# A change to a kernel

A Trainium2 kernel in raw Bass. Each change is traced through the code before it is run; then its result is given, and at the end why.

## The inputs

From the reference program:

~~~python
kernel_name = 'mk_vit_tower_d1_tok_img1024_r4_3ddd13'
~~~

The reference program's inputs, by name, type and shape:

~~~text
x: float32 [16, 3, 256, 256]
L0_tok_scharr: float32 [2, 1, 3, 3]
L0_attn_gamma: float32 [256]
L0_attn_beta: float32 [256]
L0_attn_LR: float32 [64]
L0_attn_LI: float32 [64]
L0_attn_CR: float32 [256, 64]
L0_attn_CI: float32 [256, 64]
L0_attn_D: float32 [256]
L0_ffn_w_gate: float32 [1024, 256]
L0_ffn_w_up: float32 [1024, 256]
L0_ffn_w_down: float32 [256, 1024]
~~~

## The kernel

This version passes the check below. Parts that the changes do not touch are left out, as marked.

~~~python
import math
from contextlib import ExitStack
from itertools import islice
import concourse.bass as bass
import numpy as np
from concourse import mybir
def build_vit_block(nc, x, scharr, gamma, beta, lam_re, lam_im, c_re, c_im, d_skip, w_gate, w_up, w_down, out):
    fp32, fp16, bf16, i32 = mybir.dt.float32, mybir.dt.float16, mybir.dt.bfloat16, mybir.dt.int32
    ALU, ACT, AX = mybir.AluOpType, mybir.ActivationFunctionType, mybir.AxisListType
    B, CH, L, H = x.shape
    P = 128
    S2 = L // P
# ... lines 13 to 15 left out
    IC = INNER // P
    HI = INNER // 2
    assert 2 * N == P and S2 == 2 and KC == 2 and CH == 3
# ... lines 19 to 27 left out
    KS = 4096.0
    UG = 4
    NU = B // 2 * S2
    NUG = NU // UG
# ... lines 32 to 38 stand in the diff
    PIECES = (4, 4, 4, 5, 5, 4, 3, 0)
    PRE = 4
    FINE = 16
    LN2_HI = 0.693359375
# ... lines 43 to 49 left out
    filters = nc.dram_tensor("filters", (H, P + L, 2), fp16, kind="Internal").ap()
    seam_rows = nc.dram_tensor("seam_rows", (S2, B, H), fp32, kind="Internal").ap()
    ctx = ExitStack()
    with ctx:
        def sb(name, shape, dt):
            return ctx.enter_context(nc.sbuf_tensor(name, shape, dt))
        def sem(name):
            return ctx.enter_context(nc.semaphore(name))
        psum = ctx.enter_context(nc.psum_tensor("psum", [P, 8, 512], fp32))
        bank = [psum[:, i, :] for i in range(8)]
        h = sb("h", [P, NT, H], fp32)
        zhi = sb("zhi", [P, NT, H], fp16)
        zlo = sb("zlo", [P, NT, H], fp16)
# ... lines 63 to 69 stand in the diff
        raw0 = sb("raw0", [P, IC * H], fp32)
# ... lines 71 to 80 stand in the diff
        pq = sb("pq", [P, 2, INNER], fp16)
        tern = (pq[:, :, :].rearrange("p a n -> p (a n)").bitcast(bf16),
                img[:, 2 * WN:5 * WN // 2].bitcast(bf16), img[:, 5 * WN // 2:3 * WN].bitcast(bf16))
        pT = mixed[:, 0:INNER].bitcast(bf16).rearrange("p (a o t) -> p a o t", a=2, o=IC)
        ysb = mixed[:, INNER:INNER + 2 * H].rearrange("p (a n) -> p a n", a=2)
        xq = mixed[:, INNER + 2 * H:INNER + 3 * H].bitcast(fp16).rearrange("p (a n) -> p a n", a=2)
        xT = mixed[:, INNER + 3 * H:INNER + 4 * H].bitcast(bf16).rearrange("p (a k t) -> p a k t", a=2, k=KC)
        ident32 = sb("ident32", [P, P], fp32)
        ident16 = sb("ident16", [P, P], fp16)
# ... lines 90 to 98 stand in the diff
        winv = sb("winv", [P, 3], fp32)
        wq = sb("wq", [P, 3], fp32)
        sm = sb("sm", [P, 36], fp32)
        smi = sb("smi", [P, 2], i32)
        F = sb("F", [P, 14, 2 * FINE], fp32)
        FI = sb("FI", [P, 2 * FINE], i32)
        work = toe[:, :, :, :, :].rearrange("p q c l e -> p (q c l e)").bitcast(fp32)
        basis, basis_sum, basis_tmp = (work[:, i * L:(i + 1) * L] for i in range(3))
        ge = work[0:2 * B, 18 * L:18 * L + 3 * (H + 2)].rearrange("p (y w) -> p y w", y=3)
        he = work[0:2 * B, 22 * L:24 * L].rearrange("p (o w) -> p o w", o=2)
        seam_x = work[0:2 * B, 8 * L:8 * L + CH * 3 * H].rearrange("p (c w) -> p c w", c=CH)
# ... lines 110 to 114 left out
        beta_b = sb("beta_b", [P, H], fp32)
        d_b = sb("d_b", [P, H], fp32)
        kpair = sb("kpair", [P, KC, P + L, 2], fp16)
        bias = sb("bias", [P, S2, H], fp32)
# ... lines 119 to 125 stand in the diff
        fam = sb("fam", [P, GT], fp32)
        fr = sb("fr", [P, 5, GT], fp32)
        fri = sb("fri", [P, GT], i32)
        xsc = sb("xsc", [P, NT], fp32)
        gsc = sb("gsc", [P, 3, NT], fp32)
# ... lines 131 to 144 left out
        s_patch = [sem(f"s_patch{i}") for i in range(S2 * NUG)]
# ... lines 146 to 154 left out
        s_ccTs = sem("s_ccTs")
# ... lines 156 to 165 left out
        s_kd = sem("s_kd")
        s_bias = sem("s_bias")
        s_red = sem("s_red")
        s_gray = sem("s_gray")
# ... lines 170 to 175 stand in the diff
        s_st = sem("s_st")
        s_nr = sem("s_nr")
        s_z = sem("s_z")
        s_zhi = sem("s_zhi")
        s_zlo = sem("s_zlo")
        s_flip = sem("s_flip")
        s_fhi = sem("s_fhi")
        s_flo = sem("s_flo")
        s_hb = sem("s_hb")
        s_toe = [sem(f"s_toe{i}") for i in range(TS)]
        s_conv = sem("s_conv")
# ... lines 187 to 214 left out
        class Chain:
            def __init__(self, eng, s, per_round, rnd):
                self.eng, self.s, self.per, self.rnd, self.n = eng, s, per_round, rnd, 0
            def step(self, ins):
                self.n += 1
                ins.then_inc(self.s, 1)
                self.eng.wait_ge(self.s, self.per * self.rnd + self.n)
            def end(self):
                assert self.n == self.per, (self.n, self.per)
        def from_start(g, c, lag):
            return not isinstance(g, int) or GT * g + c >= lag
        def moment_steps(stats, mean, v, t, factor, shift):
            me, se, mo, so = (stats[:, :, i] for i in (1, 2, 4, 5))
            nc.vector.tensor_tensor(v, se, so, op=ALU.add)
            yield nc.vector.tensor_tensor(t, me, mo, op=ALU.add)
            nc.vector.tensor_scalar(mean, t, 0.5, None, ALU.mult)
            nc.vector.tensor_scalar(v, v, factor / H, shift, ALU.mult, ALU.add)
            yield nc.vector.scalar_tensor_tensor(out=t, in0=t, scalar=-0.5, in1=me, op0=ALU.mult, op1=ALU.add)
            yield nc.vector.tensor_tensor(t, t, t, op=ALU.mult)
            yield nc.vector.scalar_tensor_tensor(out=v, in0=t, scalar=factor, in1=v, op0=ALU.mult, op1=ALU.add)
        def rsqrt_steps(v, y, yi, t):
            yield nc.vector.tensor_scalar(yi, v.bitcast(i32), -0.5, 1597463007.0, ALU.mult, ALU.add)
            src = yi.bitcast(fp32)
            for _ in range(3):
                yield nc.vector.tensor_tensor(t, src, src, op=ALU.mult)
                yield nc.vector.scalar_tensor_tensor(out=t, in0=t, scalar=-0.5, in1=v, op0=ALU.mult, op1=ALU.mult)
                yield nc.vector.scalar_tensor_tensor(out=y, in0=t, scalar=1.5, in1=src, op0=ALU.add, op1=ALU.mult)
                src = y
# ... lines 243 to 248 stand in the diff
        def cen_slots(r, i, count):
# ... lines 250 to 255 stand in the diff
            weights = (w_gate, w_up, w_down)
            def load_unit(u):
                if u >= UG:
                    sp.wait_ge(s_gray, u - UG + 1)
                sp.dma_start(img_u[:, u % UG].rearrange("p b c w -> p (b c) w"), view[u // 2, u % 2]).then_inc(s_img[u % UG], 16)
            def load_seam():
                for r in range(2):
                    sp.dma_start(seam_x[B * r:B * r + B, :, :],
                                 x[:, :, P - 2 + r:P + 1 + r, :].rearrange("b c y w -> b c (y w)")).then_inc(s_seamx, 16)
            def load_small():
                for half in (0, N):
                    sp.dma_start(sm[half:half + N, 0:1], lam_re.rearrange("(n a) -> n a", a=1)).then_inc(s_small, 16)
                    sp.dma_start(sm[half:half + N, 1:2], lam_im.rearrange("(n a) -> n a", a=1)).then_inc(s_small, 16)
                sp.dma_start(cc[:, :, 0, :], c_re.rearrange("(k p) n -> p k n", p=P)).then_inc(s_small, 16)
                sp.dma_start(cc[:, :, 1, :], c_im.rearrange("(k p) n -> p k n", p=P)).then_inc(s_small, 16)
                for k in range(KC):
                    for i, vec in enumerate((gamma, d_skip)):
                        sp.dma_start(gd[:, i, k:k + 1], vec[k * P:(k + 1) * P].rearrange("(p a) -> p a", a=1)).then_inc(s_small, 16)
                sp.dma_start(beta_b[:, :], beta.rearrange("(a n) -> a n", a=1).broadcast_to((P, H))).then_inc(s_small, 16)
                sp.dma_start(d_b[:, :], d_skip.rearrange("(a n) -> a n", a=1).broadcast_to((P, H))).then_inc(s_small, 16)
            def load_weights(i):
                if i:
                    sp.wait_ge(s_gray, NU)
                dst = raw[i].rearrange("p (o n) -> p o n", n=weights[i].shape[1])
                sp.dma_start(dst, weights[i].rearrange("(o p) n -> p o n", p=P)).then_inc(s_raw[i], 16)
            def patch(g, s):
                sp.wait_ge(s_h, UG * g + 3 + s)
# ... lines 283 to 292 stand in the diff
            load_unit(1)
            load_small()
            for u in range(2, NU):
                load_unit(u)
                if u == 6:
                    sp.wait_ge(s_seam, 1)
                    sp.dma_start(seam_rows.rearrange("s b w -> (s b) w"), he[:, 0, :]).then_inc(s_seamd, 16)
                    sp.wait_ge(s_seamd, 16)
                if u >= UG and u % UG == UG - 1:
                    for s in range(S2):
                        patch(u // UG - 1, s)
                if u == 8:
                    load_weights(0)
            sp.wait_ge(s_kpair, 1)
# ... lines 307 to 327 stand in the diff
                sp.dma_start(out[b, s * P:(s + 1) * P, :], h[:, n, :]).then_inc(s_store, 16)
            sp.wait_ge(s_store, 16 * NT)
        @block.gpsimd
        def _(pool):
            G = nc.gpsimd
            for m in (shift, identb, ident32, ident16, flip):
                pool.memset(m[:, :, :] if m is shift else m[:, :], 0.0).then_inc(s_fill, 1)
            pool.wait_ge(s_fill, 5)
            for dy in range(3):
                pool.affine_select(out=shift[:, dy, :], in_=shift[:, dy, :], compare_op=ALU.not_equal, fill=BS / 2,
                                   base=1 - dy, pattern=[[-1, P]], channel_multiplier=1).then_inc(s_sel, 1)
            pool.memset(gparts[:, :, :, :, :], 0.0).then_inc(s_fill, 1)
# ... lines 340 to 347 left out
            pool.affine_select(out=flip[:, :], in_=flip[:, :], compare_op=ALU.not_equal, fill=1.0, base=1 - P,
                               pattern=[[1, P]], channel_multiplier=1).then_inc(s_sel, 1)
            link = Chain(pool, s_p, 0, 0).step
            def ts(dst, src, a, b, op0, op1=ALU.bypass):
                link(pool.tensor_scalar(dst, src, a, b, op0=op0, op1=op1))
# ... lines 353 to 383 left out
            def modes():
# ... lines 385 to 411 left out
                tt(gr, t2, t1, ALU.subtract)
# ... lines 413 to 415 left out
                yield
# ... lines 417 to 421 left out
                tt(hr, t2, t1, ALU.subtract)
# ... lines 423 to 425 left out
                yield
# ... lines 427 to 430 left out
                tt(ft[:, 0:FINE], ta, tb, ALU.subtract)
                ts(ta, ci, hr, None, ALU.mult)
                ts(tb, cr, hi, None, ALU.mult)
                pool.tensor_tensor(ft[:, FINE:], ta, tb, op=ALU.add).then_inc(s_modes, 1)
                yield
            def edge_sum(u):
# ... lines 437 to 442 stand in the diff
                    if m >= UG:
                        pool.wait_ge(s_flip, m - UG + 1)
                    _, s, q, _ = pair_at(m)
                    pool.tensor_tensor(znat[:, 1, s, q:q + 2, :], z32[:, s, q:q + 2, :], znat[:, 0, s, q:q + 2, :],
                                       op=ALU.subtract).then_inc(s_zlo, 1)
# ... lines 448 to 459 stand in the diff
            pool.wait_ge(s_bias, 1)
            with pool.Fori(0, NG) as r:
                ch = bass.ds(CG * r, CG)
                for s in range(S2):
                    t = slice(B * s, B * s + B)
                    pool.tensor_tensor(h[:, t, ch], h[:, t, ch], bias[:, s:s + 1, ch].broadcast_to((P, B, CG)), op=ALU.add).then_inc(s_hb, 1)
            def centre(r, i):
# ... lines 467 to 472 left out
                pool.tensor_tensor(cen_slots(r, i, 2), h[:, n:n + 2, :], mean, op=ALU.subtract).then_inc(s_cen, 1)
# ... lines 474 to 484 left out
            for n in range(NT + LAG + 1):
                if n > LAG:
                    add_down(n - LAG - 1)
                if 1 <= n <= NT:
                    quantize(n - 1)
                r, c = divmod(n, GT)
                if r < NT // GT - 1:
                    for i in {3: (0, 2), 4: (4, 6)}.get(c, ()):
                        centre(r + 1, i)
        @block.scalar
        def _(act):
# ... lines 496 to 502 stand in the diff
                if u == 0:
                    act.wait_ge(s_fill, 6)
                if u >= PS:
                    act.wait_ge(s_edge, u - PS + 1)
                nc.scalar.activation(gparts[:, u % PS, 0, :, 1:H + 1], gray[:, u % GS], ACT.Copy).then_inc(s_ghi, 1)
            def magnitudes(u):
                act.wait_ge(s_edge, u + 1)
                if u >= 2:
# ... lines 511 to 516 stand in the diff
                    if m >= UG:
                        act.wait_ge(s_flip, m - UG + 1)
                    _, s, q, _ = pair_at(m)
                    nc.scalar.activation(znat[:, 0, s, q:q + 2, :], z32[:, s, q:q + 2, :], ACT.Copy).then_inc(s_zhi, 1)
            def turned(m):
                act.wait_ge(s_flip, m + 1)
# ... lines 523 to 529 stand in the diff
                nc.scalar.activation(tern[i], raw[i], ACT.Abs,
                                     accum_out=wsum[:, i:i + 1]).then_inc(s_wsum, 1)
            def weight_back(i):
                for k in range(KC):
                    act.wait_ge(s_wT, KC * i + k + 1)
                    src = bank[2 + k].bitcast(bf16)
                    if i < 2:
                        nc.scalar.activation((wgT, wuT)[i][:, k, :], src, ACT.Copy).then_inc(s_wTs, 1)
                    else:
                        nc.scalar.activation(wdT[:, :, k * P:(k + 1) * P], src.rearrange("p (o n) -> p o n", n=P),
# ... lines 540 to 543 left out
            for k in range(TAIL):
                if k + 2 < NU:
                    red(k + 2)
                if k + 1 < NU:
# ... lines 548 to 566 stand in the diff
                weight_back(i)
            nc.scalar.activation(spare[:, :], ones[:, 0:1], ACT.Silu)
            def x_quantize(r, c):
                n = GT * r + c
# ... lines 571 to 574 left out
                nc.scalar.activation(xq[:, c % 2:c % 2 + 1, :], cen_slots(r + c // GT, c % GT, 1), ACT.Copy, bias=HMAGIC,
                                     scale=xsc[:, bass.ds(n, 1)]).then_inc(s_xq, 1)
            def x_back(r, c):
# ... lines 578 to 581 left out
                nc.scalar.activation(xT[:, c % 2].rearrange("p k t -> p (k t)"), bank[4][:, 0:H // 2].bitcast(fp16),
                                     ACT.Copy, bias=-HMAGIC).then_inc(s_xTs, 1)
            def silu(r, c):
# ... lines 585 to 588 left out
                nc.scalar.activation(gate[:, c % 2].rearrange("p (j n) -> p j n", j=2), psum[:, 0:2, :], ACT.Silu,
                                     scale=gsc[:, 0, bass.ds(n, 1)]).then_inc(s_silu, 1)
            def p_back(r, c):
# ... lines 592 to 595 left out
                nc.scalar.activation(pT[:, c % 2].rearrange("p o t -> p (o t)"), bank[5].bitcast(fp16),
                                     ACT.Copy, bias=-HMAGIC).then_inc(s_pTs, 1)
            def y_scale(r, c):
# ... lines 599 to 603 left out
                nc.scalar.activation(ysb[:, c % 2, :], bank[6][:, 0:H], ACT.Copy, scale=ysc[:, c % GT:c % GT + 1]).then_inc(s_ysb, 1)
            def step(r, c, tiles_left=True):
                if from_start(r, c, LAG + 1):
                    y_scale(r, c - LAG - 1)
                if tiles_left:
                    x_back(r, c)
                if from_start(r, c, LAG):
                    p_back(r, c - LAG)
                if from_start(r, c, 1) and (tiles_left or c == 0):
                    silu(r, c - 1)
                if tiles_left and not (isinstance(r, int) and GT * r + c == NT - 1):
                    x_quantize(r, c + 1)
            x_quantize(0, 0)
            for c in range(GT):
                step(0, c)
            with act.Fori(1, NT // GT - 1) as r:
                for c in range(GT):
                    step(r, c)
            for c in range(GT):
                step(NT // GT - 1, c)
            for c in range(LAG):
                step(NT // GT, c, False)
            y_scale(NT // GT, -1)
        @block.tensor
        def _(pe):
            T = nc.tensor
# ... lines 630 to 636 stand in the diff
                    dst = bank[2 * (u % 2) + o]
                    for dx in range(3):
                        for i, (bp, gp) in enumerate(((0, 0), (0, 1), (1, 0))):
                            last = T.matmul(dst, bparts[:, bp, 3 * o + dx, :], gparts[:, u % PS, gp, :, dx:dx + H],
                                            start=(dx + i == 0), stop=(dx + i == 4))
                last.then_inc(s_edge, 1)
            def turn_round(m):
# ... lines 644 to 657 stand in the diff
                for k in range(KC):
                    last = T.transpose(bank[7][:, k * P:(k + 1) * P], cc[:, k].rearrange("p a n -> p (a n)"), ident32[:, :])
                last.then_inc(s_ccT, 1)
            def weight_total(i):
                pe.wait_ge(s_wsum, i + 1)
                T.matmul(bank[i % 2][:, 0:1], ones[:, 0:P], wsum[:, i:i + 1], start=True, stop=True).then_inc(s_wtot, 1)
            def weight_transposed(i):
                pe.wait_ge(s_tern, i + 1)
                for k in range(KC):
                    if KC * i + k >= 2:
                        pe.wait_ge(s_wTs, KC * i + k - 1)
                    for o in range(IC):
                        at = o * H + k * P if i < 2 else k * INNER + o * P
                        last = T.transpose(bank[2 + k][:, 64 * o:64 * o + 64].bitcast(bf16), tern[i][:, at:at + P], identb[:, :])
# ... lines 672 to 679 stand in the diff
                    last = T.matmul(bank[6][:, s * H:(s + 1) * H], basis_sum[:, s * P:(s + 1) * P], ccTb[:, :], start=True, stop=True)
                last.then_inc(s_K, 1)
            def largest_tap():
                pe.wait_ge(s_kmax, 1)
                T.transpose(bank[7][0:1, 0:P], ksc[:, 0:1], ident32[:, :]).then_inc(s_kmT, 1)
                pe.wait_ge(s_krow, 1)
                T.matmul(bank[7][:, 256:257], ones[0:1, 0:P], ksc[0:1, 1:2], start=True, stop=True).then_inc(s_kbc, 1)
            for k in range(TAIL):
                if k < NU:
# ... lines 689 to 726 stand in the diff
                    weight_transposed(g // 3 - 1)
            for i in range(2):
                convolve_far(i)
            def x_transpose(r, c):
# ... lines 731 to 734 left out
                for k in range(KC):
                    last = T.transpose(bank[4][:, 64 * k:64 * k + 64].bitcast(fp16), xq[:, c % 2, k * P:(k + 1) * P], ident16[:, :])
                last.then_inc(s_xT, 1)
            def gate_up(r, c):
                n = GT * r + c
                pe.wait_ge(s_xTs, n + 1)
                for w, b0, freed, done in ((wgT, 0, s_silu, s_gate), (wuT, 2, s_prod, s_up)):
                    if from_start(r, c, 1):
                        pe.wait_ge(freed, n)
                    for j in range(2):
                        for k in range(KC):
                            last = T.matmul(bank[b0 + j], xT[:, c % 2, k, :], w[:, k, HI * j:HI * j + HI],
                                            start=(k == 0), stop=(k == KC - 1))
                    last.then_inc(done, 1)
            def p_transpose(r, c):
# ... lines 750 to 753 left out
                for o in range(IC):
                    last = T.transpose(bank[5][:, 64 * o:64 * o + 64].bitcast(fp16), pq[:, c % 2, o * P:(o + 1) * P], ident16[:, :])
                last.then_inc(s_pT, 1)
            def down(r, c):
# ... lines 758 to 761 left out
                else:
                    pe.wait_ge(s_cadd, NG + PRE - 1)
                for o in range(IC):
                    last = T.matmul(bank[6][:, 0:H], pT[:, c % 2, o, :], wdT[:, o, :], start=(o == 0), stop=(o == IC - 1))
                last.then_inc(s_y, 1)
            def step(r, c, tiles_left=True):
                if tiles_left:
                    x_transpose(r, c)
                if from_start(r, c, LAG):
                    p_transpose(r, c - LAG)
                if from_start(r, c, 1) and (tiles_left or c == 0):
                    gate_up(r, c - 1)
                if isinstance(r, int) and r == 0:
                    for i in range(2, PRE) if c == 0 else range(far_pair(c), far_pair(c) + 2) if far_pair(c) else ():
                        convolve_far(i)
                if from_start(r, c, LAG):
                    down(r, c - LAG)
# ... lines 779 to 786 left out
        def _(dve):
# ... lines 788 to 791 left out
            for dy in range(3):
                for o in range(2):
                    for dx in range(3):
                        m = band[:, 3 * o + dx, :]
                        tap = taps[:, 9 * o + 3 * dy + dx:9 * o + 3 * dy + dx + 1]
                        if dy == 0:
                            ins = V.tensor_scalar(m, shift[:, 0, :], tap, None, ALU.mult)
                        else:
                            ins = V.scalar_tensor_tensor(out=m, in0=shift[:, dy, :], scalar=tap, in1=m, op0=ALU.mult, op1=ALU.add)
                link(ins)
            link(V.tensor_copy(bparts[:, 0], band[:, :, :]))
            V.tensor_tensor(bparts[:, 1], band[:, :, :], bparts[:, 0], op=ALU.subtract).then_inc(s_band, 1)
# ... lines 804 to 811 left out
            def seam_taps(y):
                for dx in range(3):
                    for o in range(2):
                        tap = taps[0:2 * B, 9 * o + 3 * y + dx:9 * o + 3 * y + dx + 1]
                        if y == dx == 0:
                            ins = V.tensor_scalar(he[:, o, :], ge[:, 0, 0:H], tap, None, ALU.mult)
                        else:
                            ins = V.scalar_tensor_tensor(out=he[:, o, :], in0=ge[:, y, dx:dx + H], scalar=tap, in1=he[:, o, :],
# ... lines 820 to 824 left out
            def ternary(i):
# ... lines 826 to 832 left out
                V.tensor_scalar(tern[i], raw[i], MAGIC, None, ALU.subtract).then_inc(s_tern, 1)
            def mode_matrices():
# ... lines 835 to 837 left out
                V.tensor_tensor(ccTb[:, :], ccT[:, :], beta_b[:, :], op=ALU.mult).then_inc(s_ccTs, 1)
                link(V.tensor_tensor(d_b[:, :], d_b[:, :], beta_b[:, :], op=ALU.mult))
                link(V.tensor_tensor(gd[:, 2, :], gd[:, 0, :], gd[:, 1, :], op=ALU.mult))
            def inverse_norm():
                dve.wait_ge(s_norm2, 1)
                V.reciprocal(sm[:, 23:24], sm[:, 18:19]).then_inc(s_inv2, 1)
            def mode_basis():
                dve.wait_ge(s_modes, 1)
                def over(a, b):
                    return (a.rearrange("p (c o) -> p c o", o=1).broadcast_to((P, FINE, FINE)),
                            b.rearrange("p (o f) -> p o f", o=1).broadcast_to((P, FINE, FINE)))
                def square(a):
                    return a.rearrange("p (c f) -> p c f", c=FINE)
                er, ei, ft = F[:, 11, :], F[:, 12, :], F[:, 13, :]
                ca, fa = over(ft[:, 0:FINE], er[:, 0:FINE])
                cb, fb = over(ft[:, FINE:], ei[:, 0:FINE])
                V.tensor_tensor(square(basis), ca, fa, op=ALU.mult)
                link(V.tensor_tensor(square(basis_tmp), cb, fb, op=ALU.mult))
                link(V.tensor_tensor(basis, basis, basis_tmp, op=ALU.subtract))
                V.tensor_tensor_scan(basis_sum, ones[:, :], basis, 0.0, ALU.mult, ALU.add).then_inc(s_basis, 1)
            def filter_taps():
                dve.wait_ge(s_K, 1)
                V.tensor_tensor(bias[:, :, :], bank[6].rearrange("p (s w) -> p s w", s=S2),
                                d_b[:, :].rearrange("p (a w) -> p a w", a=1).broadcast_to((P, S2, H)), op=ALU.add).then_inc(s_bias, 1)
                for k in range(KC):
                    ins = V.tensor_scalar(kf[:, k, :], bank[7][:, k * L:(k + 1) * L], gd[:, 0, k:k + 1], None, ALU.mult)
                link(ins)
                for k in range(KC):
                    ins = V.tensor_tensor(kf[:, k, 0:1], kf[:, k, 0:1], gd[:, 2, k:k + 1], op=ALU.add)
                link(ins)
                V.tensor_reduce(ksc[:, 0:1], kf[:, :, :], axis=AX.XY, op=ALU.max, apply_absolute_value=True).then_inc(s_kmax, 1)
            def filter_parts():
                dve.wait_ge(s_kmT, 1)
                link(V.tensor_reduce(ksc[0:1, 1:2], bank[7][0:1, 0:P], axis=AX.X, op=ALU.max))
                V.tensor_scalar(ksc[0:1, 1:2], ksc[0:1, 1:2], 1e-30, None, ALU.max).then_inc(s_krow, 1)
                dve.wait_ge(s_kbc, 1)
                link(V.reciprocal(ksc[:, 3:4], bank[7][:, 256:257]))
                link(V.tensor_scalar(ksc[:, 3:4], ksc[:, 3:4], KS, None, ALU.mult))
                link(V.tensor_scalar(ksc[:, 4:5], bank[7][:, 256:257], 1.0 / (KS * ZS), None, ALU.mult))
# ... lines 877 to 886 stand in the diff
                dve.wait_ge(s_ghi, u + 1)
                V.tensor_tensor(gparts[:, u % PS, 1, :, 1:H + 1], gray[:, u % GS], gparts[:, u % PS, 0, :, 1:H + 1],
                                op=ALU.subtract).then_inc(s_glo, 1)
            def token_stats(g, s):
                dve.wait_ge(s_patch[S2 * g + s], 16)
                for i in range(4):
                    ins = V.bn_stats(st[:, 4 * s + i, :], h[:, B * s + 4 * g + i, :])
# ... lines 894 to 906 stand in the diff
                _, s, q, _ = pair_at(m)
                V.tensor_tensor(znat[:, 1, s, q:q + 2, :], z32[:, s, q:q + 2, :], znat[:, 0, s, q:q + 2, :],
                                op=ALU.subtract).then_inc(s_zlo, 1)
            def tokens(g):
                for m in range(UG * g, UG * g + UG):
                    if g == NUG - 1 and m % UG >= 2:
                        low_part(m - 2)
                    if m >= UG:
                        dve.wait_ge(s_zlo, m - UG + 1)
                    _, s, q, t = pair_at(m)
                    for i in range(2):
                        n = 4 * s + q + i
                        ins = V.tensor_scalar(z32[:, s, q + i, :], h[:, t + i, :], mv[:, n:n + 1], nr[:, 1, n:n + 1], ALU.subtract, ALU.mult)
                    ins.then_inc(s_z, 1)
                if g == NUG - 1:
                    low_part(UG * NUG - 2)
                    low_part(UG * NUG - 1)
# ... lines 924 to 960 stand in the diff
                dve.wait_ge(s_conv, count + groups)
                dst = h[:, t0:t0 + tiles, g * CG:(g + groups) * CG]
                V.scalar_tensor_tensor(out=dst, in0=bank[bank_no][:, 0:groups * CG * tiles].rearrange("p (c t) -> p t c", t=tiles),
                                       scalar=ksc[:, 4:5], in1=dst, op0=ALU.mult, op1=ALU.add).then_inc(s_cadd, groups)
            def add_far(i):
                add_conv(i, B, B, NG + i, conv_bank(NG + i), 1 if i < PRE else 2)
            for g in range(NG):
                if g in (0, 5, 8):
                    ternary((0, 5, 8).index(g))
                dve.wait_ge(s_hb, S2 * (g + 1))
                add_conv(g, 0, NT, g, conv_bank(g))
            def stats(r, i):
                V.bn_stats(fst[:, i, :], h[:, GT * r + i, :]).then_inc(s_fst, 1)
            def moments(r):
                dve.wait_ge(s_fst, GT * (r + 1))
                ch = Chain(dve, s_mom, 4, r)
                for ins in moment_steps(fst, fmv[:, :], fr[:, 0, :], fr[:, 2, :], 1.0, EPS):
                    ch.step(ins)
                    yield
                ch.end()
            def inverse_deviations(r):
                ch = Chain(dve, s_std, 10, r)
                for ins in rsqrt_steps(fr[:, 0, :], fr[:, 1, :], fri[:, :], fr[:, 2, :]):
                    ch.step(ins)
                    yield
# ... lines 986 to 989 left out
            def group_scales(r):
                dve.wait_ge(s_fam, GT // 2 * (r + 1))
                ch = Chain(dve, s_fr, 4, r)
# ... lines 993 to 1015 left out
            def product(r, c, piece):
# ... lines 1017 to 1030 left out
                V.tensor_scalar(lim, am, gsc[:, 1, bass.ds(n, 1)], CLIP, ALU.mult, ALU.max).then_inc(s_am, 1)
                next(piece, None)
                dve.wait_ge(s_am, 2 * n + 2)
                V.tensor_scalar(sc, inv, QMAX, gsc[:, 2, bass.ds(n, 1)], ALU.mult, ALU.min).then_inc(s_psc, 1)
# ... lines 1035 to 1037 left out
            def step(r, c, norms):
                if r == 0:
                    for i in range(1, PRE) if c == 0 else (far_pair(c - 1),) if far_pair(c - 1) else ():
                        add_far(i)
                piece = islice(norms, PIECES[c])
                if from_start(r, c, 1):
                    product(r, c - 1, piece)
                else:
                    for _ in piece:
                        pass
            dve.wait_ge(s_cadd, NG)
# ... lines 1049 to 1054 left out
            for r in range(NT // GT):
# ... lines 1056 to 1058 left out
                if r == 0:
                    dve.wait_ge(s_cadd, 2 * NG)
# ... lines 1061 to 1082 left out
~~~

## The check

Each version is built for the chip and then run in the instruction-level simulator with its race detector on. The run must end, and the outputs must be finite and agree with the reference within bounds. A version can fail by a data race, a semaphore race, a deadlock, NaN or inf, wrong values, a read of memory that it has not written, or a refusal by the build. The simulator fills memory that was never written with NaN and refuses most reads of bytes that still belong to an earlier tile.

## Change 1, to the kernel above

~~~diff
--- before.py
+++ after.py
@@ -32,7 +32,9 @@
     GS, PS = 4, 3
     CG = 16
     NG = H // CG
-    TS = 4
+    TS = 6
+    ACT_TOKENS = 2
+    POOL_LOW = 11
     NT = B * S2
     GT = 8
     LAG = 4
@@ -63,7 +65,7 @@
         wgT = sb("wgT", [P, KC, INNER], bf16)
         wuT = sb("wuT", [P, KC, INNER], bf16)
         wdT = sb("wdT", [P, IC, H], bf16)
-        toe = sb("toe", [P, TS, CG, P, 2], fp16)
+        toe = sb("toe", [P, TS - 2, CG, P, 2], fp16)
         img = sb("img", [P, UG * 2 * CH * H], fp32)
         img_u = img[:, :].rearrange("p (q b c w) -> p q b c w", q=UG, b=2, c=CH)
         cen = img[:, 0:2 * GT * H].rearrange("p (i w) -> p i w", w=H)
@@ -71,10 +73,17 @@
         gate = raw0[:, :].rearrange("p (a n) -> p a n", a=2)
         WN = IC * H
         raw = (raw0[:, :], img[:, 0:WN], img[:, WN:2 * WN])
-        mixed = sb("mixed", [P, GS * 2 * H], fp32)
-        gray = mixed[:, :].rearrange("p (u b w) -> p u b w", u=GS, b=2)
-        gparts = sb("gparts", [P, PS, 2, 2, H + 2], fp16)
-        maps = sb("maps", [P, 2, 2, 2, H], fp32)
+        gray_b = sb("gray_b", [P, GS * 2 * H], fp32)
+        gray = gray_b[:, :].rearrange("p (u b w) -> p u b w", u=GS, b=2)
+        maps_b = sb("maps_b", [P, 8 * H], fp32)
+        maps = maps_b[:, :].rearrange("p (u o b w) -> p u o b w", u=2, o=2, b=2)
+        toe_slot = [toe[:, i] for i in range(TS - 2)] + \
+                   [m[:, :].bitcast(fp16).rearrange("p (c l e) -> p c l e", c=CG, e=2) for m in (maps_b, gray_b)]
+        GPN, BN = PS * 4 * (H + 2) // 2, 6 * P
+        mixed = sb("mixed", [P, GPN + BN + 3 * P], fp32)
+        gparts = mixed[:, 0:GPN].bitcast(fp16).rearrange("p (u e b w) -> p u e b w", u=PS, e=2, b=2)
+        band = mixed[:, GPN:GPN + BN].rearrange("p (i r) -> p i r", r=P)
+        shift = mixed[:, GPN + BN:GPN + BN + 3 * P].rearrange("p (i r) -> p i r", r=P)
         z32 = sb("z32", [P, 2, UG, H], fp32)
         znat = sb("znat", [P, 2, 2, UG, H], fp16)
         prod = z32[:, :, :, :].rearrange("p s b w -> p (s b w)").rearrange("p (a n) -> p a n", a=2)
@@ -90,9 +99,7 @@
         identb = sb("identb", [P, P], bf16)
         ones = sb("ones", [P, L], fp32)
         flip = sb("flip", [P, P], fp16)
-        shift = sb("shift", [P, 3, P], fp32)
         taps = sb("taps", [P, 18], fp32)
-        band = sb("band", [P, 6, P], fp32)
         bparts = sb("bparts", [P, 2, 6, P], fp16)
         wsum = sb("wsum", [P, 3], fp32)
         wmean = sb("wmean", [P, 3], fp32)
@@ -119,7 +126,7 @@
         ksc = sb("ksc", [P, 6], fp32)
         st = sb("st", [P, 8, 6], fp32)
         mv = sb("mv", [P, 8], fp32)
-        nr = sb("nr", [P, 3, 8], fp32)
+        nr = sb("nr", [P, 4, 8], fp32)
         nri = sb("nri", [P, 8], i32)
         fst = sb("fst", [P, GT, 6], fp32)
         fmv = sb("fmv", [P, GT], fp32)
@@ -170,6 +177,7 @@
         s_g1 = sem("s_g1")
         s_ghi = sem("s_ghi")
         s_glo = sem("s_glo")
+        s_glo_late = sem("s_glo_late")
         s_edge = sem("s_edge")
         s_abs = sem("s_abs")
         s_h = sem("s_h")
@@ -243,6 +251,18 @@
         def pair_at(m):
             g, j = divmod(m, UG)
             return g, j % 2, 2 * (j // 2), B * (j % 2) + UG * g + 2 * (j // 2)
+        def low_gray_done(eng, u):
+            if u < POOL_LOW:
+                eng.wait_ge(s_glo, u + 1)
+            else:
+                eng.wait_ge(s_glo_late, u - POOL_LOW + 1)
+        def turns_at(k):
+            g, c = divmod(k - 11, UG)
+            if g < 0 or g >= NUG or (g and c > 1):
+                return ()
+            return (c,) if g == 0 else (UG * g + 2 * c, UG * g + 2 * c + 1)
+        def turn_bank(m):
+            return 4 if m < UG else 4 + 2 * (m % 2)
         def far_pair(c):
             i = PRE + 2 * (c - 1)
             return i if PRE <= i < NG else None
@@ -250,6 +270,8 @@
             return cen[:, bass.ds((r % 2) * GT + i, count), :]
         def conv_bank(g):
             return 4 + g % 4 if g < NG + PRE else 7
+        def toeplitz_waits(eng, i):
+            eng.wait_ge(s_toe[i % TS], 16 * (i // TS + 1))
         @block.sync
         def _(sp):
             view = x.rearrange("(k b) c (s p) w -> k s p (b c) w", b=2, s=S2)
@@ -283,10 +305,17 @@
                 row = (P - 1) * (1 - s)
                 sp.dma_start(h[row:row + 1, B * s + 4 * g:B * s + 4 * g + 4, :],
                              seam_rows[s:s + 1, 4 * g:4 * g + 4, :]).then_inc(s_patch[S2 * g + s], 16)
-            def load_toeplitz(g, q, off):
-                rows = filters[bass.ds((g + q) * CG, CG), off + 1:off + 2, 0:1]
+            def load_toeplitz(i):
+                if i == TS - 2:
+                    sp.wait_ge(s_h, NU)
+                elif i == TS - 1:
+                    low_gray_done(sp, NU - 1)
+                elif i >= TS:
+                    sp.wait_ge(s_conv, i - TS + 1)
+                half, g = divmod(i, NG)
+                rows = filters[g * CG:(g + 1) * CG, P * half + 1:P * half + 2, 0:1]
                 src = bass.AP(rows.tensor, rows.offset, [[2, P], [2 * (P + L), CG], [1, 2 * P]])
-                sp.dma_start(toe[:, q].rearrange("p c l e -> p c (l e)"), src).then_inc(s_toe[q], 16)
+                sp.dma_start(toe_slot[i % TS].rearrange("p c l e -> p c (l e)"), src).then_inc(s_toe[i % TS], 16)
             sp.dma_start(taps[:, :], scharr.rearrange("o i y x -> i (o y x)").broadcast_to((P, 18))).then_inc(s_taps, 16)
             load_unit(0)
             load_seam()
@@ -307,21 +336,14 @@
             sp.dma_start(filters.rearrange("(k p) l c -> p k (l c)", p=P),
                          kpair[:, :, :, :].rearrange("p k l c -> p k (l c)")).then_inc(s_kd, 16)
             sp.wait_ge(s_kd, 16)
-            for q in range(TS):
-                load_toeplitz(0, q, 0)
-                if q == 1:
-                    for s in range(S2):
-                        patch(NUG - 1, s)
+            for i in range(TS - 2):
+                load_toeplitz(i)
             for i in (1, 2):
                 load_weights(i)
-            with sp.Fori(1, NG // TS) as r:
-                for q in range(TS):
-                    sp.wait_ge(s_conv, TS * (r - 1) + q + 1)
-                    load_toeplitz(TS * r, q, 0)
-            with sp.Fori(0, NG // TS) as r:
-                for q in range(TS):
-                    sp.wait_ge(s_conv, NG + TS * (r - 1) + q + 1)
-                    load_toeplitz(TS * r, q, P)
+            for s in range(S2):
+                patch(NUG - 1, s)
+            for i in range(TS - 2, S2 * NG):
+                load_toeplitz(i)
             for n in range(NT):
                 sp.wait_ge(s_out, n + 1)
                 s, b = divmod(n, B)
@@ -437,6 +459,10 @@
                 pool.wait_ge(s_abs, u + 1)
                 t = B * (u % 2) + 2 * (u // 2)
                 pool.tensor_tensor(h[:, t:t + 2, :], maps[:, u % 2, 0], maps[:, u % 2, 1], op=ALU.add).then_inc(s_h, 1)
+            def low_gray(u):
+                pool.wait_ge(s_ghi, u + 1)
+                pool.tensor_tensor(gparts[:, u % PS, 1, :, 1:H + 1], gray[:, u % GS], gparts[:, u % PS, 0, :, 1:H + 1],
+                                   op=ALU.subtract).then_inc(s_glo_late, 1)
             def low_parts(g):
                 for m in range(UG * g, UG * g + UG):
                     pool.wait_ge(s_zhi, m + 1)
@@ -448,12 +474,15 @@
             powers = modes()
             for _ in islice(powers, 3):
                 pass
-            for k in range(NU + 2):
+            for k in range(NU + 3):
+                if POOL_LOW <= k + 1 < NU:
+                    low_gray(k + 1)
                 if 1 <= k <= NU:
                     edge_sum(k - 1)
                 if k < NU:
-                    next(powers, None)
-                g, c = divmod(k - 9, UG)
+                    for _ in islice(powers, 2 if k == 0 else 1):
+                        pass
+                g, c = divmod(k - 10, UG)
                 if 0 <= g < NUG - 1 and c == 0:
                     low_parts(g)
             pool.wait_ge(s_z, UG * NUG)
@@ -496,7 +525,7 @@
             def red(u):
                 act.wait_ge(s_img[u % UG], 16 * (u // UG + 1))
                 if u >= GS:
-                    act.wait_ge(s_glo, u - GS + 1)
+                    low_gray_done(act, u - GS)
                 nc.scalar.activation(gray[:, u % GS], img_u[:, u % UG, :, 0, :], ACT.Copy, scale=GRAY[0] * XS).then_inc(s_red, 1)
             def high_gray(u):
                 act.wait_ge(s_gray, u + 1)
@@ -511,6 +540,17 @@
                     act.wait_ge(s_h, u - 1)
                 nc.scalar.activation(maps[:, u % 2].rearrange("p o b w -> p o (b w)"), psum[:, 2 * (u % 2):2 * (u % 2) + 2, :],
                                      ACT.Abs, scale=1.0 / (XS * BS)).then_inc(s_abs, 1)
+            def tokens(g):
+                act.wait_ge(s_nr, 15 * (g + 1))
+                for m in range(UG * g, UG * g + UG):
+                    if m >= UG:
+                        act.wait_ge(s_zlo, m - UG + 1)
+                    _, s, q, t = pair_at(m)
+                    for i in range(2):
+                        n = 4 * s + q + i
+                        ins = nc.scalar.activation(z32[:, s, q + i, :], h[:, t + i, :], ACT.Identity, bias=nr[:, 3, n:n + 1],
+                                                   scale=nr[:, 1, n:n + 1])
+                    ins.then_inc(s_z, 1)
             def high_parts(g):
                 for m in range(UG * g, UG * g + UG):
                     act.wait_ge(s_z, m + 1)
@@ -523,7 +563,7 @@
                 t = pair_at(m)[3]
                 for part, dst, done in ((0, zhi, s_fhi), (1, zlo, s_flo)):
                     if part == 0 or m < UG * (NUG - 1):
-                        src = bank[4 + 2 * (m % 2) + part].rearrange("p (b w) -> p b w", b=2)
+                        src = bank[turn_bank(m) + part].rearrange("p (b w) -> p b w", b=2)
                         nc.scalar.activation(dst[:, t:t + 2, :], src, ACT.Copy).then_inc(done, 1)
             def weight_sum(i):
                 act.wait_ge(s_raw[i], 16)
@@ -548,19 +588,19 @@
                     high_gray(k + 1)
                 if 1 <= k <= NU:
                     magnitudes(k - 1)
-                if k == 5:
+                if k == 3:
                     for i in range(2):
                         act.wait_ge(s_angle, i + 1)
                         nc.scalar.activation(F[:, 9 + i, :], F[:, 7 + i, :], ACT.Sin).then_inc(s_sin, 1)
                 if k == 13:
                     weight_sum(0)
-                g, c = divmod(k - 9, UG)
+                g, c = divmod(k - 10, UG)
                 if 0 <= g < NUG and c == 0:
+                    if g < ACT_TOKENS:
+                        tokens(g)
                     high_parts(g)
-                g, c = divmod(k - 11, UG)
-                if 0 <= g < NUG and c < 2:
-                    turned(UG * g + 2 * c)
-                    turned(UG * g + 2 * c + 1)
+                for m in turns_at(k - 1):
+                    turned(m)
             weight_sum(1)
             weight_sum(2)
             for i in range(3):
@@ -630,7 +670,7 @@
             def edges(u):
                 if u == 0:
                     pe.wait_ge(s_band, 1)
-                pe.wait_ge(s_glo, u + 1)
+                low_gray_done(pe, u)
                 if u >= 2:
                     pe.wait_ge(s_abs, u - 1)
                 for o in range(2):
@@ -644,14 +684,15 @@
                 pe.wait_ge(s_zlo, m + 1)
                 if m == 0:
                     pe.wait_ge(s_sel, 7)
-                if m == UG:
+                if m == UG + 1:
                     pe.wait_ge(s_kpair, 1)
-                if m >= 2:
-                    pe.wait_ge(s_fhi, m - 1)
-                    pe.wait_ge(s_flo, m - 1)
+                before = m if m <= UG else m - 1
+                if before:
+                    pe.wait_ge(s_fhi, before)
+                    pe.wait_ge(s_flo, before)
                 _, s, q, _ = pair_at(m)
-                T.matmul(bank[4 + 2 * (m % 2)], flip[:, :], znat[:, 0, s, q:q + 2, :], start=True, stop=True)
-                T.matmul(bank[5 + 2 * (m % 2)], flip[:, :], znat[:, 1, s, q:q + 2, :], start=True, stop=True).then_inc(s_flip, 1)
+                T.matmul(bank[turn_bank(m)], flip[:, :], znat[:, 0, s, q:q + 2, :], start=True, stop=True)
+                T.matmul(bank[turn_bank(m) + 1], flip[:, :], znat[:, 1, s, q:q + 2, :], start=True, stop=True).then_inc(s_flip, 1)
             def modes_transposed():
                 pe.wait_ge(s_small, 16 * NSMALL)
                 pe.wait_ge(s_sel, 7)
@@ -672,8 +713,7 @@
                     last.then_inc(s_wT, 1)
             def filter_products():
                 pe.wait_ge(s_basis, 1)
-                pe.wait_ge(s_fhi, UG)
-                pe.wait_ge(s_flo, UG)
+                pe.wait_ge(s_ccTs, 1)
                 for k in range(KC):
                     T.matmul(bank[7][:, k * L:(k + 1) * L], ccT[:, k * P:(k + 1) * P], basis, start=True, stop=True)
                 for s in range(S2):
@@ -689,38 +729,37 @@
                     edges(k)
                 if k == 2:
                     modes_transposed()
+                if k == 10:
+                    filter_products()
                 if k == 12:
-                    filter_products()
-                if k == 13:
                     largest_tap()
-                g, c = divmod(k - 10, UG)
-                if 0 <= g < NUG and c < 2:
-                    turn_round(UG * g + 2 * c)
-                    turn_round(UG * g + 2 * c + 1)
+                for m in turns_at(k):
+                    turn_round(m)
                 if k == NU:
                     weight_total(0)
-            def convolve(g, slot, t_count, rnd, dst, free):
-                pe.wait_ge(s_toe[slot], 16 * (rnd + 1))
+            def convolve(i, t_count, dst, free):
+                toeplitz_waits(pe, i)
+                g, blocks = i % NG, toe_slot[i % TS]
                 if free is not None:
                     pe.wait_ge(s_cadd, free)
                 for c in range(CG):
                     o = dst[:, c * t_count:(c + 1) * t_count]
                     zh, zl = zhi[:, 0:t_count, g * CG + c], zlo[:, 0:t_count, g * CG + c]
-                    T.matmul(o, toe[:, slot, c, :, 0], zh, start=True, stop=False)
-                    T.matmul(o, toe[:, slot, c, :, 0], zl, start=False, stop=False)
-                    last = T.matmul(o, toe[:, slot, c, :, 1], zh, start=False, stop=True)
+                    T.matmul(o, blocks[:, c, :, 0], zh, start=True, stop=False)
+                    T.matmul(o, blocks[:, c, :, 0], zl, start=False, stop=False)
+                    last = T.matmul(o, blocks[:, c, :, 1], zh, start=False, stop=True)
                 last.then_inc(s_conv, 1)
             def convolve_far(i):
                 g = NG + i
                 if i < PRE:
-                    convolve(i, i % TS, B, g // TS, bank[conv_bank(g)], g - 3)
+                    convolve(g, B, bank[conv_bank(g)], g - 3)
                 else:
                     half = i % 2 * CG * B
-                    convolve(i, i % TS, B, g // TS, bank[conv_bank(g)][:, half:half + CG * B], g if i % 2 == 0 else None)
+                    convolve(g, B, bank[conv_bank(g)][:, half:half + CG * B], g if i % 2 == 0 else None)
             pe.wait_ge(s_fhi, UG * NUG)
             pe.wait_ge(s_flo, UG * NUG)
             for g in range(NG):
-                convolve(g, g % TS, NT, g // TS, bank[conv_bank(g)], g - 3 if g >= 4 else None)
+                convolve(g, NT, bank[conv_bank(g)], g - 3 if g >= 4 else None)
                 if g in (3, 6):
                     weight_total(g // 3)
                 if g in (5, 8, 11):
@@ -877,10 +916,11 @@
                 link(V.tensor_scalar(kf[:, :, :], kf[:, :, :], ksc[:, 3:4], None, ALU.mult))
                 link(V.tensor_copy(kpair[:, :, P:, 0], kf[:, :, :]))
                 V.tensor_tensor(kpair[:, :, P:, 1], kf[:, :, :], kpair[:, :, P:, 0], op=ALU.subtract).then_inc(s_kpair, 1)
-            def to_gray(u):
+            def to_gray(u, between):
                 dve.wait_ge(s_red, u + 1)
                 dst, q = gray[:, u % GS], u % UG
                 V.scalar_tensor_tensor(out=dst, in0=img_u[:, q, :, 1, :], scalar=GRAY[1] * XS, in1=dst, op0=ALU.mult, op1=ALU.add).then_inc(s_g1, 1)
+                next(between, None)
                 dve.wait_ge(s_g1, u + 1)
                 V.scalar_tensor_tensor(out=dst, in0=img_u[:, q, :, 2, :], scalar=GRAY[2] * XS, in1=dst, op0=ALU.mult, op1=ALU.add).then_inc(s_gray, 1)
             def low_gray(u):
@@ -894,13 +934,19 @@
                 ins.then_inc(s_st, 1)
             def token_scales(g):
                 dve.wait_ge(s_st, 2 * (g + 1))
-                ch = Chain(dve, s_nr, 14, g)
+                if g:
+                    dve.wait_ge(s_z, UG * g)
+                ch = Chain(dve, s_nr, 15, g)
                 v, y, t = (nr[:, i, :] for i in range(3))
                 for ins in moment_steps(st, mv[:, :], v, t, (1.0 + EPS) / ZS ** 2, (EPS / ZS) ** 2):
                     ch.step(ins)
+                    yield
                 for ins in rsqrt_steps(v, y, nri[:, :], t):
                     ch.step(ins)
+                    yield
+                ch.step(V.scalar_tensor_tensor(out=nr[:, 3, :], in0=mv[:, :], scalar=-1.0, in1=y, op0=ALU.mult, op1=ALU.mult))
                 ch.end()
+                yield
             def low_part(m):
                 dve.wait_ge(s_zhi, m + 1)
                 dve.wait_ge(s_flip, m - UG + 1)
@@ -924,37 +970,44 @@
             def low_turned(m):
                 dve.wait_ge(s_flip, m + 1)
                 t = pair_at(m)[3]
-                V.tensor_copy(zlo[:, t:t + 2, :], bank[5 + 2 * (m % 2)].rearrange("p (b w) -> p b w", b=2)).then_inc(s_flo, 1)
-            to_gray(0)
+                V.tensor_copy(zlo[:, t:t + 2, :], bank[turn_bank(m) + 1].rearrange("p (b w) -> p b w", b=2)).then_inc(s_flo, 1)
+            scales = iter(())
+            to_gray(0, scales)
             for k in range(TAIL):
-                if k < NU:
+                if k < POOL_LOW:
                     low_gray(k)
+                next(scales, None)
                 if k + 1 < NU:
-                    to_gray(k + 1)
+                    to_gray(k + 1, scales)
+                next(scales, None)
                 if k == 0:
                     seam_gray()
                 if 1 <= k <= 3:
                     seam_taps(k - 1)
                 if k == 3:
                     seam_sum()
+                    inverse_norm()
                 if k == 4:
                     mode_matrices()
-                if k == 5:
-                    inverse_norm()
+                if k == 10:
+                    mode_basis()
                 if k == 12:
-                    mode_basis()
-                if k == 14:
                     filter_taps()
-                if k == 15:
+                if k == 13:
                     filter_parts()
                 g, c = divmod(k - 7, UG)
                 if 0 <= g < NUG:
                     if c < 2:
                         token_stats(g, c)
                     if c == 1:
-                        token_scales(g)
+                        scales = token_scales(g)
+                        for _ in islice(scales, 3):
+                            pass
                     if c == 2:
-                        tokens(g)
+                        for _ in scales:
+                            pass
+                        if g >= ACT_TOKENS:
+                            tokens(g)
             for m in range(UG * (NUG - 1), UG * NUG):
                 low_turned(m)
             def add_conv(g, t0, tiles, count, bank_no, groups=1):
~~~

### Trace

1. Hunks in order.
- Constants: `TS` 4→6, new `ACT_TOKENS = 2`, `POOL_LOW = 11`.
- `toe` keeps 4 slots; slots 4 and 5 alias `maps_b` and `gray_b`.
- `mixed` now holds `gparts`, `band`, `shift` (and later `pT`, `ysb`, `xq`, `xT`); `nr` grows to 4 rows.
- New `s_glo_late`, `low_gray_done`, `turns_at`, `turn_bank` (m<4: banks 4/5), `toeplitz_waits`.
- SP: `load_toeplitz(i)` unrolled over 32 loads; `patch(3, s)` moved behind the weight loads.
- Pool: `low_gray(u)` for u 11..15; `powers` two steps at k=0; `low_parts` at k−10.
- ACT: `tokens(g)` for g<2, Sin at k=3, `turned` by `turns_at(k-1)`.
- PE: `turn_round` waits; `filter_products` drops `s_fhi`/`s_flo`, gains `s_ccTs`; moved to k=10, `largest_tap` k=12.
- DVE: `token_scales` becomes a 15-step generator interleaved in `to_gray`; `mode_basis` 10, `filter_taps` 12, `filter_parts` 13.

2. Sizes. P=128, L=256, H=256, NG=16, NU=16, NUG=4, NT=32, B=16. `bank[2+k].bitcast(bf16)` copied into `wgT[:, k, :]` gives INNER=1024. A Toeplitz slot is 16·128·2 fp16 = 8192 B; `maps_b` and `gray_b` are 2048 fp32 = 8192 B each. `mixed` = 1548+768+384 = 2700 fp32; `xT` ends at 1024+4·256 = 2048. Space grows by about 2.6 KB less 4.6 KB for the removed tensors plus nothing else of size; the total cannot be formed.

3. Slots 4 and 5. i=4 waits `s_h >= 16`: the Pool `edge_sum(15)` is the last reader of `maps`, after the ACT writes via `s_abs`. i=5 waits `s_glo_late >= 5`: Pool `low_gray(15)` reads `gray` last, after `s_ghi` 16, which follows `s_gray`. i≥6 waits `s_conv >= i-5`, meaning convolution i−6 has ended; convolutions run 0..15 then 16..31 through `convolve_far`. `s_toe` for i=31: slot 1, 16·6=96; slot 1 receives i=1,7,13,19,25,31, six loads. Consistent.

4. Slots 0..3 alias `work`. Loads 0..3 follow `s_kpair` and `s_kd`; `filter_parts` comes after `s_kbc`, so after the PE matmuls reading `basis`. The seam region was stored with `s_seamd` waited. Closed.

5. `mixed` aliasing. FFN writes to `xq`, `xT`, `pT` fall in `gparts`/`band`. The final `gparts` reader is `edges(15)`; ACT waits `s_edge >= 16` in `magnitudes(15)` before `x_quantize`. Pool's `low_gray(15)` precedes `edges(15)` through `low_gray_done`. `gparts` is zeroed by the memset, waited at `s_fill >= 6`. `band` is 1548..2316, `shift` 2316..2700: disjoint.

6. Pool `low_gray(u)` overwrites `gparts` slot u%3 low half; `s_ghi >= u+1` follows `high_gray`'s `s_edge >= u-2` wait. Slot of u=11 was last written by DVE at u=8, ordered through `edges(8)`. DVE issues u=0..10, `s_glo` reaches 11.

7. Deadlock question around the modes. Pool advances three steps, then two at k=0; ACT does Sin at k=3 waiting `s_angle`; DVE `inverse_norm` at k=3. Pool's waits inside `modes` are left out. If Pool blocks at k=1 on `s_sin` or `s_inv2`, it has issued `edge_sum(0)`. ACT at k=3 does `magnitudes(2)` needing `s_h >= 1`: met. `red(5)` needs `s_glo >= 2` and unit 5 loaded (`s_gray >= 2`); `high_gray(4)` needs `s_edge >= 2`. DVE reaches k=3 with `to_gray(4)` needing `s_red >= 5` from ACT k=2. PE k=2 `modes_transposed` needs only small loads. No cycle on the printed lines.

8. Token chain, g=0. SP `patch(0,s)` at u=7 waits `s_h >= 3, 4`. DVE: stats at k=7, 8; `token_scales(0)` three steps at k=8, three at k=9, the rest drained at c==2 (k=9). Steps: 4+10+1 = 15, `s_nr` 15. ACT k=10 `tokens(0)` waits 15. ACT k=10 first needs `high_gray(11)`: `s_gray >= 12`, DVE k=10 `to_gray(11)`, issued before `mode_basis`. `magnitudes(9)` needs `edges(9)`. Pool `low_parts(0)` at k=10 follows `low_gray(11)` and `edge_sum(9)`, both fed by ACT k=10 ahead of `tokens`.

9. `mv`/`nr` reuse. `token_scales(g)` waits `s_z >= 4g` before rewriting, covering the ACT reads for g=1, 2. For g=1 at DVE k=12 it needs ACT k=10: reachable. For g=2 at DVE k=16 it needs ACT k=14 `tokens(1)`, which needs `s_nr` 30 (DVE k=13 drain). `s_z` increments: ACT 1..8, then DVE from k=17 after waiting `s_z >= 8`: ordered. `st` is rewritten at `token_stats(g+1, 0)` after the drain. Arithmetic: h·y + (−mean·y) equals (h−mean)·y.

10. DVE k=12 order: `filter_taps` waits `s_K`, PE k=10 `filter_products` waits `s_basis` from DVE k=10. PE k=11: `edges(11)` needs Pool k=10, `turn_round(0)` needs `s_zlo >= 1`. PE k=12: `edges(12)` needs Pool k=11 `low_gray(12)`, after `low_parts(0)` (all four `s_zhi` from ACT k=10) and ACT k=11. `largest_tap` waits `s_kmax` (DVE k=12), `s_krow` (DVE k=13 after `to_gray(14)`, needing `red(14)` at ACT k=12, which is that step's first item and needs `s_glo >= 11`). ACT k=12 ends with `turned(0)`; PE `turn_round(1)` waits `s_fhi >= 1`. ACT k=12 `high_gray(13)` needs `s_gray` 14 and `s_edge` 11; `magnitudes(11)` needs `s_h >= 10`. All met.

11. ACT k=14: `high_parts(1)` m=4 waits `s_flip >= 1`, m=7 waits `s_flip >= 4`: `turn_round(3)` at PE k=14. That waits `s_fhi >= 3`, i.e. `turned(2)`, which ACT issues at k with `turns_at(k-1) = (2,)`: k−1=13, k=14. In the ACT loop, `high_parts(g)` stands before `for m in turns_at(k - 1)`. So at k=14, g=(14−10)/4=1, c=0: `tokens(1)`, then `high_parts(1)`, then `turned(2)`.

12. Following that through. `high_parts(1)`, m=7: `act.wait_ge(s_flip, m - UG + 1)` = `s_flip >= 4`. `s_flip` increments once per `turn_round`; value 4 requires `turn_round(3)`. `turns_at(14)`: divmod(3,4) = (0,3) → (3,). In `turn_round(3)`, `before = m` = 3, so `pe.wait_ge(s_fhi, 3)`. `s_fhi` is incremented only in ACT `turned`: `turned(0)` at k=12, `turned(1)` at k=13, giving 2. The third increment is `turned(2)`, behind the blocked wait in ACT's in-order queue. ACT waits on PE, PE waits on ACT. The `if m >= UG` wait is printed in the kernel inside `high_parts`, unchanged. In the old code PE turned 0..3 at k=10, 11 and ACT at k=11, 12, ahead of `high_parts(1)` at k=13, so the cycle is new.

13. Earlier faults? Banks 4/5 for m<4 are serialised by `before`. `filter_products` on bank 7 waits `s_ccTs`; whether that follows the read of bank 7 depends on left-out lines of `mode_matrices`, where `ccTb` is computed from `ccT`. Bank 6 has no earlier writer now. `tokens(1)` m=4..7 waits `s_zlo >= 1..4`, covering Pool's and, via `s_zhi`, ACT's reads of `z32`. DVE `filter_parts` and PE bank 7 accesses are chained by `s_kmax`, `s_kmT`, `s_krow`, `s_kbc`; `filter_taps` reads complete before the `s_kmax` reduce through `link`. No race is shown before k=14.

14. Weighing. The cycle ACT `s_flip >= 4` ↔ PE `s_fhi >= 3` forms on every schedule at step 14 of the loops. No certain fault precedes it; a race or refusal in unseen lines is only possible. The forecast is a deadlock.

Verdict before the run: it deadlocks (chance of passing: 3 in 100).

### Result

The version deadlocked.

~~~text
DeadlockException: Deadlock detected!
simulate(): machine quiescent with 18 timeline(s) still parked — deadlock:
  core 0 I-123: parked on SemWait { wait: SyncWait { sync_type: semaphore, id: 154, ant_name: Some("s_h"), wait_mode: sem_ge_imm, wait_value: Some(15), wait_reg: None }, receive_overhead_ns: 0 }
  core 0 I-1904: parked on SemWait { wait: SyncWait { sync_type: semaphore, id: 161, ant_name: Some("s_fhi"), wait_mode: sem_ge_imm, wait_value: Some(3), wait_reg: None }, receive_overhead_ns: 12 }
  core 0 I-4569: parked on SemWait { wait: SyncWait { sync_type: semaphore, id: 159, ant_name: Some("s_zlo"), wait_mode: sem_ge_imm, wait_value: Some(8), wait_reg: None }, receive_overhead_ns: 7 }
  core 0 I-551: parked on SemWait { wait: SyncWait { sync_type: semaphore, id: 158, ant_name: Some("s_zhi"), wait_mode: sem_ge_imm, wait_value: Some(8), wait_reg: None }, receive_overhead_ns: 8 }
[cut]
~~~

## Trying a fix

Step 12 found it. The message's `s_fhi` wait for 3 is `turn_round(3)` on PE; ACT's opposing wait, `s_flip` for 4, is in the cut part. `s_h` 15, `s_zhi` 8 and `s_zlo` 8 are SP, Pool and DVE behind that cycle. `turned(2)` has to precede `high_parts(1)`.

~~~diff
--- before.py
+++ after.py
@@ -595,4 +595,6 @@
                 if k == 13:
                     weight_sum(0)
+                for m in turns_at(k - 1):
+                    turned(m)
                 g, c = divmod(k - 10, UG)
                 if 0 <= g < NUG and c == 0:
@@ -600,6 +602,4 @@
                         tokens(g)
                     high_parts(g)
-                for m in turns_at(k - 1):
-                    turned(m)
             weight_sum(1)
             weight_sum(2)
~~~

At k=14 `turned(2)` needs only `turn_round(2)` from PE k=13. It lets `turn_round(3)` raise `s_flip` to 4, so `high_parts(1)` ends. No other step has both kinds of work, so their order stays. The remaining risk is a fault hidden behind the cycle: `turned(14)` and `turned(15)` now fall at k=25, and `TAIL` is left out; the far convolutions and reused buffers have not been exercised either. Chance of passing: 77 in 100.

The patched version passed the check.

The pass confirms that the swap in the ScalarE loop cures the deadlock; the patched version was not run on a chip. The printed part of the message shows only PE's side of the cycle; that ACT's `s_flip` wait is in the cut part is inferred from the code, and the pass bears it out. The waits and every part of the change stay. The patch adds one ordering: at k = 14 `tokens(1)` and `high_parts(1)` now stand behind the `s_flip` wait of `turned(2)`. The pass also shows no hidden fault in the simulator, the `TAIL` bound included. No second place needs mending.

## Why change 1 failed

ScalarE's queue is strict FIFO (the Trainium skill, "PSUM — Partial Sum Buffer"), so an increment that stands behind a blocked wait cannot release it, directly or through another engine. Before the change, all four first `turned` calls stood ahead of `high_parts(1)` in that queue, which protected the same wait. The unpatched waits are unsatisfiable on any schedule, so a chip would hang too (not run).

The trace in hindsight. Steps 11 and 12 decided it and hold. Step 2 is false in "about 2.6 KB less 4.6 KB": per partition, `mixed` grows 2608 B and `gray_b` adds 8192 B, while `gparts` (6192 B), `band` and `shift` (4608 B) go, net 0 B, plus 32 B for `nr`. Step 7 is false in "needs only small loads": `modes_transposed` also has `pe.wait_ge(s_sel, 7)`, a count that Pool raises; the verdict does not turn on it. Steps 7 and 13 rested on left-out lines; the patched version's pass with those lines unchanged clears them for the simulator.

To carry over. When a change staggers producer and consumer calls across per-engine step loops in raw Bass, expand each step where two such calls meet on the same engine and check that every increment of that engine which a wait in its queue needs, directly or through another engine, is issued ahead of that wait.
